# Ordering of the Vector, Scalar and Tensor engines around the weighed-rows PSUM banks in the edge convolution

A Trainium2 kernel in raw Bass, reviewed for correctness before it was run.

## The reference

~~~python
import numpy as np
import jax
import jax.numpy as jnp
def _softmax(x, axis=-1):
    return jax.nn.softmax(x, axis=axis)
def _gelu(x):
    return jax.nn.gelu(x, approximate=True)
def _silu(x):
    return jax.nn.silu(x)
def _sigmoid(x):
    return jax.nn.sigmoid(x)
def _layernorm(x, axis=-1, eps=1e-05):
    m = jnp.mean(x, axis=axis, keepdims=True)
    v = jnp.var(x, axis=axis, keepdims=True)
    return (x - m) / jnp.sqrt(v + eps)
def _scatter_add(tgt, idx, src, axis=0):
    return tgt.at[idx].add(src)
def _segment_sum(src, seg, n):
    return jax.ops.segment_sum(src, seg, n)
kernel_name = 'mk_gnn_resnorm_d4_gnn_r16_5ee241'
def setup_inputs(seed: int=0):
    np.random.seed(seed)
    _w = jnp.asarray
    def _rec_inputs():
        import jax
        import jax.numpy as jnp
        _gk = jax.random.key(seed)
        x = -0.0004402 + 1 * jax.random.normal(jax.random.fold_in(_gk, 1), (6250, 16), jnp.float32)
        src = jax.random.randint(jax.random.fold_in(_gk, 2), (200000,), 0, 6250, jnp.int32)
        dst = jnp.minimum((6250 * jax.random.uniform(jax.random.fold_in(_gk, 3), (200000,)) ** 2.0).astype(jnp.int32), 99999)
        _o = jnp.argsort(dst, stable=True)
        src = src[_o]
        dst = dst[_o]
        edge_attr_16 = -3.57403e-05 + 0.999761 * jax.random.normal(jax.random.fold_in(_gk, 12), (200000, 16), jnp.float32)
        edge_attr_8 = -5.3897e-05 + 0.999841 * jax.random.normal(jax.random.fold_in(_gk, 13), (200000, 8), jnp.float32)
        edge_type_8 = jax.random.randint(jax.random.fold_in(_gk, 15), (200000,), 0, 8, jnp.int32)
        node_vec1 = -0.00472126 + 0.997171 * jax.random.normal(jax.random.fold_in(_gk, 16), (6250, 1), jnp.float32)
        return (x, src, dst, edge_attr_16, edge_attr_8, edge_type_8, node_vec1)
    x, src, dst, edge_attr_16, edge_attr_8, edge_type_8, node_vec1 = _rec_inputs()
    def _L0_gnn_setup():
        import jax, jax.numpy as jnp
        import numpy as np
        N_NODES = 1875
        N_EDGES = 18750
        IN_FEATS = 16
        OUT_FEATS = 16
        EDGE_DIM = 16
        key = jax.random.key(seed)
        ks = jax.random.split(key, 8)
        feat = jax.random.normal(ks[0], (N_NODES, IN_FEATS), dtype=jnp.float32)
        efeat = jax.random.normal(ks[1], (N_EDGES, EDGE_DIM), dtype=jnp.float32)
        W_msg = jax.random.normal(ks[2], (EDGE_DIM, IN_FEATS * OUT_FEATS), dtype=jnp.float32) * 0.1
        b_msg = jnp.zeros((IN_FEATS * OUT_FEATS,), dtype=jnp.float32)
        W_attn = jax.random.normal(ks[3], (EDGE_DIM, IN_FEATS * OUT_FEATS), dtype=jnp.float32) * 0.1
        b_attn = jnp.zeros((IN_FEATS * OUT_FEATS,), dtype=jnp.float32)
        src = jax.random.randint(ks[4], (N_EDGES,), 0, N_NODES, dtype=jnp.int32)
        dst = jax.random.randint(ks[5], (N_EDGES,), 0, N_NODES, dtype=jnp.int32)
        return {'feat': feat, 'efeat': efeat, 'W_msg': W_msg, 'b_msg': b_msg, 'W_attn': W_attn, 'b_attn': b_attn, 'src': src, 'dst': dst}
    _L0_gnn_all = _L0_gnn_setup()
    _L0_gnn_in = {k: v for k, v in _L0_gnn_all.items() if k in ('W_msg', 'b_msg', 'W_attn', 'b_attn')}
    del _L0_gnn_all
    def _L1_gnn_setup():
        import jax, jax.numpy as jnp
        import numpy as np
        NUM_ENTITIES = 6250
        NUM_RELATIONS = 8
        NUM_CLASSES = 16
        HIDDEN = 16
        NUM_EDGES = 200000
        def rgcn_conv(x, src, dst, edge_type, W, root, bias):
            num_nodes = x.shape[0]
            x_src = x[src]
            msg = jnp.zeros((src.shape[0], W.shape[2]), x.dtype)
            for r in range(NUM_RELATIONS):
                msg = msg + jnp.where((edge_type == r)[:, None], x_src @ W[r], jnp.zeros((), x.dtype))
            cnt = jnp.zeros((num_nodes, NUM_RELATIONS), x.dtype).at[dst, edge_type].add(1.0)
            norm = 1.0 / jnp.maximum(cnt[dst, edge_type], 1.0)
            agg = jax.ops.segment_sum(msg * norm[:, None], dst, num_segments=num_nodes)
            return agg + x @ root + bias
        key = jax.random.key(seed)
        ks = jax.random.split(key, 9)
        s = 1.0 / np.sqrt(HIDDEN)
        edge_index = jax.random.randint(ks[0], (2, NUM_EDGES), 0, NUM_ENTITIES, dtype=jnp.int32)
        edge_type = jax.random.randint(ks[1], (NUM_EDGES,), 0, NUM_RELATIONS, dtype=jnp.int32)
        return {'embed': jax.random.normal(ks[2], (NUM_ENTITIES, HIDDEN), jnp.float32), 'W1': jax.random.normal(ks[3], (NUM_RELATIONS, HIDDEN, HIDDEN), jnp.float32) * s, 'root1': jax.random.normal(ks[4], (HIDDEN, HIDDEN), jnp.float32) * s, 'b1': jnp.zeros((HIDDEN,), jnp.float32), 'W2': jax.random.normal(ks[5], (NUM_RELATIONS, HIDDEN, NUM_CLASSES), jnp.float32) * s, 'root2': jax.random.normal(ks[6], (HIDDEN, NUM_CLASSES), jnp.float32) * s, 'b2': jnp.zeros((NUM_CLASSES,), jnp.float32), 'edge_index': edge_index, 'edge_type': edge_type}
    _L1_gnn_all = _L1_gnn_setup()
    _L1_gnn_in = {k: v for k, v in _L1_gnn_all.items() if k in ('W1', 'root1', 'b1', 'W2', 'root2', 'b2')}
    del _L1_gnn_all
    def _L2_gnn_setup():
        import jax, jax.numpy as jnp
        import numpy as np
        N_NODES = 6250
        N_EDGES = 200000
        D_NODE = 16
        D_EDGE = 8
        D_HIDDEN = 16
        key = jax.random.key(seed)
        ks = jax.random.split(key, 8)
        node_features = jax.random.normal(ks[0], (N_NODES, D_NODE), dtype=jnp.float32)
        edge_attr_e3nn = jax.random.normal(ks[1], (N_EDGES, D_EDGE), dtype=jnp.float32)
        node_attr_scalar_raw = jax.random.normal(ks[2], (N_NODES, 1), dtype=jnp.float32)
        W_msg_tp = jax.random.normal(ks[3], (D_NODE, D_EDGE, D_HIDDEN), dtype=jnp.float32)
        W_msg_lin = jax.random.normal(ks[4], (D_HIDDEN, D_HIDDEN), dtype=jnp.float32)
        W_upd_tp = jax.random.normal(ks[5], (D_NODE, D_HIDDEN, D_HIDDEN), dtype=jnp.float32)
        W_upd_lin = jax.random.normal(ks[6], (D_HIDDEN, D_NODE), dtype=jnp.float32)
        edge_index = jax.random.randint(ks[7], (2, N_EDGES), 0, N_NODES, dtype=jnp.int64)
        return {'node_features': node_features, 'edge_attr_e3nn': edge_attr_e3nn, 'node_attr_scalar_raw': node_attr_scalar_raw, 'W_msg_tp': W_msg_tp, 'W_msg_lin': W_msg_lin, 'W_upd_tp': W_upd_tp, 'W_upd_lin': W_upd_lin, 'edge_index': edge_index}
    _L2_gnn_all = _L2_gnn_setup()
    _L2_gnn_in = {k: v for k, v in _L2_gnn_all.items() if k in ('W_msg_tp', 'W_msg_lin', 'W_upd_tp', 'W_upd_lin')}
    del _L2_gnn_all
    def _L3_gnn_setup():
        import jax, jax.numpy as jnp
        import numpy as np
        N_NODES = 3125
        N_EDGES = 25000
        D = 16
        E_FEAT = 8
        N_LAYERS = 3
        BN_EPS = 1e-05
        def _nnconv(x, src, dst, edge_attr, ew, eb, rw, rb):
            W = (edge_attr @ ew + eb).reshape(edge_attr.shape[0], x.shape[1], rw.shape[1])
            xj = x[src]
            msg = jnp.einsum('ei,eio->eo', xj, W)
            agg = jax.ops.segment_sum(msg, dst, num_segments=x.shape[0])
            return agg + x @ rw + rb
        def _batchnorm(x, gamma, beta):
            mean = jnp.mean(x, axis=0)
            var = jnp.mean(jnp.square(x - mean), axis=0)
            return (x - mean) * jax.lax.rsqrt(var + BN_EPS) * gamma + beta
        key = jax.random.key(seed)
        ks = jax.random.split(key, 12)
        x = jax.random.normal(ks[0], (N_NODES, D), dtype=jnp.float32)
        edge_index = jax.random.randint(ks[1], (2, N_EDGES), 0, N_NODES, dtype=jnp.int64)
        edge_attr = jax.random.normal(ks[2], (N_EDGES, E_FEAT), dtype=jnp.float32)
        s = 0.1
        edge_w = jax.random.normal(ks[3], (N_LAYERS, E_FEAT, D * D), dtype=jnp.float32) * s
        edge_b = jax.random.normal(ks[4], (N_LAYERS, D * D), dtype=jnp.float32) * s
        root_w = jax.random.normal(ks[5], (N_LAYERS, D, D), dtype=jnp.float32) * s
        root_b = jax.random.normal(ks[6], (N_LAYERS, D), dtype=jnp.float32) * s
        bn_gamma = jnp.ones((N_LAYERS - 1, D), dtype=jnp.float32)
        bn_beta = jnp.zeros((N_LAYERS - 1, D), dtype=jnp.float32)
        pred_w = jax.random.normal(ks[7], (D, D), dtype=jnp.float32) * s
        pred_b = jax.random.normal(ks[8], (D,), dtype=jnp.float32) * s
        return {'x': x, 'edge_index': edge_index, 'edge_attr': edge_attr, 'edge_w': edge_w, 'edge_b': edge_b, 'root_w': root_w, 'root_b': root_b, 'bn_gamma': bn_gamma, 'bn_beta': bn_beta, 'pred_w': pred_w, 'pred_b': pred_b}
    _L3_gnn_all = _L3_gnn_setup()
    _L3_gnn_in = {k: v for k, v in _L3_gnn_all.items() if k in ('edge_w', 'edge_b', 'root_w', 'root_b', 'bn_gamma', 'bn_beta', 'pred_w', 'pred_b')}
    del _L3_gnn_all
    return {'x': x, 'src': src, 'dst': dst, 'edge_attr_16': edge_attr_16, 'edge_attr_8': edge_attr_8, 'edge_type_8': edge_type_8, 'node_vec1': node_vec1, 'L0_gnn_W_msg': _L0_gnn_in['W_msg'], 'L0_gnn_b_msg': _L0_gnn_in['b_msg'], 'L0_gnn_W_attn': _L0_gnn_in['W_attn'], 'L0_gnn_b_attn': _L0_gnn_in['b_attn'], 'L1_gnn_W1': _L1_gnn_in['W1'], 'L1_gnn_root1': _L1_gnn_in['root1'], 'L1_gnn_b1': _L1_gnn_in['b1'], 'L1_gnn_W2': _L1_gnn_in['W2'], 'L1_gnn_root2': _L1_gnn_in['root2'], 'L1_gnn_b2': _L1_gnn_in['b2'], 'L2_gnn_W_msg_tp': _L2_gnn_in['W_msg_tp'], 'L2_gnn_W_msg_lin': _L2_gnn_in['W_msg_lin'], 'L2_gnn_W_upd_tp': _L2_gnn_in['W_upd_tp'], 'L2_gnn_W_upd_lin': _L2_gnn_in['W_upd_lin'], 'L3_gnn_edge_w': _L3_gnn_in['edge_w'], 'L3_gnn_edge_b': _L3_gnn_in['edge_b'], 'L3_gnn_root_w': _L3_gnn_in['root_w'], 'L3_gnn_root_b': _L3_gnn_in['root_b'], 'L3_gnn_bn_gamma': _L3_gnn_in['bn_gamma'], 'L3_gnn_bn_beta': _L3_gnn_in['bn_beta'], 'L3_gnn_pred_w': _L3_gnn_in['pred_w'], 'L3_gnn_pred_b': _L3_gnn_in['pred_b']}
def reference(x, src, dst, edge_attr_16, edge_attr_8, edge_type_8, node_vec1, L0_gnn_W_msg, L0_gnn_b_msg, L0_gnn_W_attn, L0_gnn_b_attn, L1_gnn_W1, L1_gnn_root1, L1_gnn_b1, L1_gnn_W2, L1_gnn_root2, L1_gnn_b2, L2_gnn_W_msg_tp, L2_gnn_W_msg_lin, L2_gnn_W_upd_tp, L2_gnn_W_upd_lin, L3_gnn_edge_w, L3_gnn_edge_b, L3_gnn_root_w, L3_gnn_root_b, L3_gnn_bn_gamma, L3_gnn_bn_beta, L3_gnn_pred_w, L3_gnn_pred_b):
    import jax
    import jax.numpy as jnp
    def _L0_gnn_ref(feat, efeat, W_msg, b_msg, W_attn, b_attn, src, dst):
        import jax, jax.numpy as jnp
        import numpy as np
        N_NODES = 1875
        N_EDGES = 18750
        IN_FEATS = 16
        OUT_FEATS = 16
        EDGE_DIM = 16
        N, in_f = feat.shape
        E = efeat.shape[0]
        w_m = (efeat @ W_msg + b_msg).reshape(E, in_f, -1)
        w_a = (efeat @ W_attn + b_attn).reshape(E, in_f, -1)
        h_src = feat[src][:, :, None]
        e1 = w_m * h_src
        e2 = w_a * h_src
        seg_max = jax.ops.segment_max(e2, dst, num_segments=N)
        ex = jnp.exp(e2 - seg_max[dst])
        denom = jax.ops.segment_sum(ex, dst, num_segments=N)
        attn = ex / denom[dst]
        ft = jax.ops.segment_sum(e1 * attn, dst, num_segments=N)
        return ft.sum(axis=1)
    def _L1_gnn_ref(embed, W1, root1, b1, W2, root2, b2, edge_index, edge_type):
        import jax, jax.numpy as jnp
        import numpy as np
        NUM_ENTITIES = 6250
        NUM_RELATIONS = 8
        NUM_CLASSES = 16
        HIDDEN = 16
        NUM_EDGES = 200000
        def rgcn_conv(x, src, dst, edge_type, W, root, bias):
            num_nodes = x.shape[0]
            x_src = x[src]
            msg = jnp.zeros((src.shape[0], W.shape[2]), x.dtype)
            for r in range(NUM_RELATIONS):
                msg = msg + jnp.where((edge_type == r)[:, None], x_src @ W[r], jnp.zeros((), x.dtype))
            cnt = jnp.zeros((num_nodes, NUM_RELATIONS), x.dtype).at[dst, edge_type].add(1.0)
            norm = 1.0 / jnp.maximum(cnt[dst, edge_type], 1.0)
            agg = jax.ops.segment_sum(msg * norm[:, None], dst, num_segments=num_nodes)
            return agg + x @ root + bias
        src, dst = (edge_index[0], edge_index[1])
        h = rgcn_conv(embed, src, dst, edge_type, W1, root1, b1)
        h = jax.nn.relu(h)
        h = rgcn_conv(h, src, dst, edge_type, W2, root2, b2)
        return jax.nn.log_softmax(h, axis=1)
    def _L2_gnn_ref(node_features, edge_attr_e3nn, node_attr_scalar_raw, W_msg_tp, W_msg_lin, W_upd_tp, W_upd_lin, edge_index):
        import jax, jax.numpy as jnp
        import numpy as np
        N_NODES = 6250
        N_EDGES = 200000
        D_NODE = 16
        D_EDGE = 8
        D_HIDDEN = 16
        n_nodes = node_features.shape[0]
        row = edge_index[0]
        col = edge_index[1]
        norm_msg_tp = 1.0 / np.float32(np.sqrt(D_NODE * D_EDGE))
        norm_upd_tp = 1.0 / np.float32(np.sqrt(D_NODE * D_HIDDEN))
        norm_lin = 1.0 / np.float32(np.sqrt(D_HIDDEN))
        x_j = node_features[col]
        m = jnp.einsum('ei,ej,ijh->eh', x_j, edge_attr_e3nn, W_msg_tp) * norm_msg_tp
        m = jax.nn.silu(m)
        m = m @ W_msg_lin * norm_lin
        agg = jax.ops.segment_sum(m, row, num_segments=n_nodes)
        u = jnp.einsum('ni,nh,ihk->nk', node_features, agg, W_upd_tp) * norm_upd_tp
        u = jax.nn.silu(u)
        u = u @ W_upd_lin * norm_lin
        return node_features + u
    def _L3_gnn_ref(x, edge_index, edge_attr, edge_w, edge_b, root_w, root_b, bn_gamma, bn_beta, pred_w, pred_b):
        import jax, jax.numpy as jnp
        import numpy as np
        N_NODES = 3125
        N_EDGES = 25000
        D = 16
        E_FEAT = 8
        N_LAYERS = 3
        BN_EPS = 1e-05
        def _nnconv(x, src, dst, edge_attr, ew, eb, rw, rb):
            W = (edge_attr @ ew + eb).reshape(edge_attr.shape[0], x.shape[1], rw.shape[1])
            xj = x[src]
            msg = jnp.einsum('ei,eio->eo', xj, W)
            agg = jax.ops.segment_sum(msg, dst, num_segments=x.shape[0])
            return agg + x @ rw + rb
        def _batchnorm(x, gamma, beta):
            mean = jnp.mean(x, axis=0)
            var = jnp.mean(jnp.square(x - mean), axis=0)
            return (x - mean) * jax.lax.rsqrt(var + BN_EPS) * gamma + beta
        src, dst = (edge_index[0], edge_index[1])
        h = x
        for i in range(N_LAYERS - 1):
            h = _nnconv(h, src, dst, edge_attr, edge_w[i], edge_b[i], root_w[i], root_b[i])
            h = _batchnorm(h, bn_gamma[i], bn_beta[i])
            h = jax.nn.relu(h)
        h = _nnconv(h, src, dst, edge_attr, edge_w[-1], edge_b[-1], root_w[-1], root_b[-1])
        h = jax.nn.relu(h)
        return h @ pred_w + pred_b
    edge_index = jnp.stack([src, dst])
    x = _layernorm(x + _L0_gnn_ref(x, edge_attr_16, L0_gnn_W_msg, L0_gnn_b_msg, L0_gnn_W_attn, L0_gnn_b_attn, src, dst), axis=-1)
    x = _layernorm(x + _L1_gnn_ref(x, L1_gnn_W1, L1_gnn_root1, L1_gnn_b1, L1_gnn_W2, L1_gnn_root2, L1_gnn_b2, edge_index, edge_type_8), axis=-1)
    x = _layernorm(x + _L2_gnn_ref(x, edge_attr_8, node_vec1, L2_gnn_W_msg_tp, L2_gnn_W_msg_lin, L2_gnn_W_upd_tp, L2_gnn_W_upd_lin, edge_index), axis=-1)
    x = _layernorm(x + _L3_gnn_ref(x, edge_index, edge_attr_8, L3_gnn_edge_w, L3_gnn_edge_b, L3_gnn_root_w, L3_gnn_root_b, L3_gnn_bn_gamma, L3_gnn_bn_beta, L3_gnn_pred_w, L3_gnn_pred_b), axis=-1)
    return x
_drawn_inputs = setup_inputs
def setup_inputs(seed=0):
    import zlib
    import numpy as np
    out = dict(_drawn_inputs(seed))
    spreads = {'L0_gnn_b_msg': (0.0, 0.1),
     'L0_gnn_b_attn': (0.0, 0.1),
     'L1_gnn_b1': (0.0, 0.1),
     'L1_gnn_b2': (0.0, 0.469),
     'L3_gnn_bn_gamma': (1.0, 0.2),
     'L3_gnn_bn_beta': (0.0, 0.1)}
    factors = {'L3_gnn_root_b': 5.091}
    for name, (base, spread) in spreads.items():
        noise = np.random.default_rng([zlib.crc32(name.encode()), seed]).standard_normal(out[name].shape)
        drawn = base * np.exp(spread * noise) if base else spread * noise
        out[name] = jnp.asarray(drawn.astype(out[name].dtype))
    for name, factor in factors.items():
        out[name] = (out[name] * factor).astype(out[name].dtype)
    return out
~~~

## The kernel before

This version failed with a data race:

~~~text
PsumBankConflict: PSUM bank conflict (core 0): DVE READ(PS) and the earlier Activation READ(PS) both use PSUM bank 6, partitions 0-31, and nothing orders them: the earlier instruction is Activation instruction #1247 and engine DVE is only synchronized with Activation instructions through #1245. Two engines may not access one 2048-byte PSUM bank within the same 32-partition quadrant at the same time, reads included and whether or not their bytes overlap (here partitions 0-127 on Activation and 0-127 on DVE): the bank is one single-ported RAM per partition and the hardware does not arbitrate. On trn2 the NEFF runs to completion and NRT reports TRAINIUM_NC_ERROR_TYPE_PSUM_COLLISION (NRT_EXEC_COMPLETED_WITH_ERR, code 1004), a colliding read can return corrupted data and a colliding Activation or DVE write is mostly dropped; measured for every pairing of a PE write, an Activation read or write and a DVE read or write in one block, clean across quadrants and across banks. Order the two with a semaphore wait, or put them on different banks. (neuron-cc's scheduler fences such pairs, in a pass concourse does not run; Tile serializes the accesses to each PSUM bank.)
Prior Instruction I-15814 : ACT Activation wait:S[h_sel]>=449 out=[dt.float32@c0yg0_set+3584:[[8064, 128], [144, 4], [1, 16]]] in=[dt.float32@PS_set+3200:[[4096, 128], [256, 4], [1, 16]], 0, 1, 0] func=ActivationFunctionType.Copy  update:S[c_al]++1
[cut]
~~~

Parts that the change does not touch are left out, as marked.

~~~python
from contextlib import ExitStack
import concourse.bass as bass
from concourse import mybir
F32 = mybir.dt.float32
I32 = mybir.dt.int32
I16 = mybir.dt.int16
BF16 = mybir.dt.bfloat16
F32R = mybir.dt.float32r
ALU = mybir.AluOpType
ACT = mybir.ActivationFunctionType
X = mybir.AxisListType.X
N, D = 6250, 16
EDGES, E = 200000, 200704
NP, NJ, JT = 6272, 56, 49
CH, T = 128, 1568
C2 = D * D
U0 = 4
LASTS = 49
TB0, NB0 = 8, 196
TB, NB = 28, 56
BIG = 1e30
SKIP = 1 << 20
A7 = 784
TBC, NBC = 56, 28
NG, HG = 24, 8
NPK = TBC - NG
A9, KT = 7, 7
EPS = 1e-5
TWO = range(2)
# ... lines 30 to 45 left out
class Blk:
    def __init__(self, i, k, n, tb, u=2):
        while not isinstance(i, int) and k >= u or k < 0:
            i, k = (i + 1, k - u) if k >= u else (i - 1, k + u)
        if isinstance(i, int):
            i, k = (u * i + k) // u, (u * i + k) % u
# ... lines 52 to 84 left out
def program(nc, io, out):
    ctx = ExitStack()
    with ctx:
        def sem(name):
            return ctx.enter_context(nc.semaphore(name))
        def signal(name):
            return Signal(sem(name))
        def sb(name, shape, dt=F32, c=ctx):
            return c.enter_context(nc.sbuf_tensor(name, shape, dt))
        def dram(name, shape, dt=F32):
            return nc.dram_tensor(name, shape, dt, kind="Internal").ap()
        V, S, PE, PO, SP = nc.vector, nc.scalar, nc.tensor, nc.gpsimd, nc.sync
# ... lines 97 to 129 left out
        PS = ctx.enter_context(nc.psum_tensor("PS", [128, 8, 512], F32))
# ... lines 131 to 164 left out
        NT = (T + 127) // 128
        pT = sb("pT", [128, NT, 2, 128], I16, setup)
        wd = [min(128, T - 128 * k) for k in range(NT)]
        FULL = 128 * (NT - 1)
# ... lines 169 to 377 left out
        L = ExitStack()
# ... lines 379 to 387 left out
        M = [sb(f"M{k}", [CH, TB0, C2], F32, L) for k in range(U0)]
        ST = [sb(f"ST{k}", [CH, 2, TB0, C2], F32, L) for k in range(U0)]
        e2 = [sb(f"e2{k}", [CH, TB0, C2], F32, L) for k in TWO]
        PX = [sb(f"PX{k}", [CH, 2, TB0, C2], F32, L) for k in TWO]
# ... lines 392 to 463 left out
        def l0_tensor():
            def weigh(b, n, message):
                if not message:
                    PE.wait_ge(l_in[b.k], b.slot(32, 32))
                if due(m := b.count(4, n - 1)):
                    PE.wait_ge(l_p if message else l_e2, m)
                for r in TWO:
                    row = 32 * (2 * (n % 2) + r)
                    mm = PE.matmul(PS[0:CH, 4 * message + 2 * (n % 2) + r, 0:C2], efT[b.k][row:row + D + 1, n // 2, :],
                                   waug[row:row + D + 1, C2 * message:C2 * message + C2])
                mm.then_inc(l_wm if message else l_wa, 1)
            def body(b):
                for n in range(4):
# ... lines 477 to 493 left out
        def l0_vector():
# ... lines 495 to 505 left out
            def forward(b, q):
# ... lines 507 to 511 left out
                if due(n := b.count(TB0, q)):
                    V.wait_ge(l_fw, n)
                prev = M[b.k][:, q - 1, :] if q else M[(b.k - 1) % U0][:, TB0 - 1, :]
                V.scalar_tensor_tensor(out=M[b.k][:, q, :], in0=prev, scalar=flb[b.k][:, q, 0:1],
                                       in1=e2[b.k % 2][:, q, :], op0=ALU.add, op1=ALU.max).then_inc(l_fw, 1)
# ... lines 517 to 534 left out
            def exp_by_source(b):
                P = PX[b.k % 2]
# ... lines 537 to 549 left out
            def messages(b, n):
                ts = slice(2 * n, 2 * n + 2)
                P = PX[b.k % 2]
# ... lines 553 to 556 left out
            def sum_step(b, q):
                s, P = ST[b.k], PX[b.k % 2]
                V.wait_ge(l_p, b.count(4, q // 2 + 1))
                if q == 0:
                    V.wait_ge(l_q, b.count(1, 1))
                    V.tensor_tensor(s[:, :, 0, :], s[:, :, 0, :], P[:, :, 0, :], ALU.add).then_inc(l_s, 1)
                else:
                    V.wait_ge(l_s, b.count(TB0, q))
                    V.scalar_tensor_tensor(out=s[:, :, q, :], in0=s[:, :, q - 1, :], scalar=flb[b.k][:, q, 1:2],
# ... lines 566 to 573 left out
            def body(b):
                last = b.on(-1) if b.on(-1).exists() else None
                logits(b, 0)
                logits(b, 1)
# ... lines 578 to 648 left out
        def chain_tensor():
            for k in TWO:
                for c in range(3):
                    of = last_s[:, c - 1, 128 * k:128 * k + 128] if c else last_m[:, 128 * k:128 * k + 128]
                    PE.transpose(PS[:, c, 0:CH], of, ident[0:CH, 0:CH]).then_inc(*t2v.up())
                PE.wait_ge(*v2t.next(3))
# ... lines 655 to 719 left out
        L = ExitStack()
# ... lines 721 to 818 left out
        L = ExitStack()
# ... lines 820 to 935 left out
        every = sb("every_weight", [128, 9, D], F32)
        gi = sb("gi", [128, 8], F32)
        s_agg = sem("aggregated")
        s_row, every_up, wide_up = signal("table_rows_stored"), signal("every_weight_loaded"), signal("weights_spread")
        tab_ps, tab_up = signal("table_rows"), signal("table_rows_copied")
        s_src, bst_done = signal("sources_loaded"), signal("sources_split")
        iota_up, before_ps, patch_in, patch_up, patch_out = (signal("iota"), signal("sums_before"), signal("patches_got"),
                                                             signal("patches"), signal("patches_put"))
        def conv_constants_pool():
            PO.iota(pick[:, :], pattern=[[128, KT]], base=0, channel_multiplier=1,
                    allow_small_or_imprecise_dtypes=True).then_inc(*iota_up.up())
            PO.iota(gi[:, :], pattern=[[1, 8]], base=0, channel_multiplier=0,
                    allow_small_or_imprecise_dtypes=True).then_inc(*iota_up.up())
        def conv_constants_vector():
            V.wait_ge(*iota_up.next(2))
            V.tensor_tensor(gi[:, :], gi[:, :], group_mask[:, :], ALU.mult).then_inc(*vd.up())
            V.wait_ge(*vd.now())
            V.tensor_reduce(pick_row[:, :], gi[:, :], X, ALU.add).then_inc(*vd.up())
        conv_constants_pool()
        conv_constants_vector()
        def split_vector(x):
            big_ = tn[:, 0:JT, :].rearrange("p (a c) f -> p c a f", c=KT)
            src_ = x[:, 0:JT, :].rearrange("p (a c) f -> p c a f", c=KT)
            V.wait_ge(*vd.now())
            V.tensor_scalar(tn[:, 0:JT, :], x[:, 0:JT, :], 4097.0, None, ALU.mult).then_inc(*vd.up())
            V.wait_ge(*vd.now())
            V.tensor_tensor(agg[:, 0:JT, :], tn[:, 0:JT, :], x[:, 0:JT, :], ALU.subtract).then_inc(*vd.up())
            V.wait_ge(*vd.now())
            V.tensor_tensor(tn[:, 0:JT, :], tn[:, 0:JT, :], agg[:, 0:JT, :], ALU.subtract).then_inc(*vd.up())
            V.wait_ge(*vd.now())
            for c in range(KT):
                V.tensor_copy(parts[:, 0, c, :].rearrange("p (a f) -> p a f", a=A9), big_[:, c, :, :]).then_inc(*vd.up())
                V.tensor_tensor(parts[:, 1, c, :].rearrange("p (a f) -> p a f", a=A9), src_[:, c, :, :],
                                big_[:, c, :, :], ALU.subtract).then_inc(*vd.up())
            V.wait_ge(*vd.now())
        def expand_sync(R, table, rows, weights, always):
            for q in range(8):
                SP.dma_start(every[D * q:D * q + D, 0:8, :], weights).then_inc(*every_up.up(16))
                if always is not None:
                    SP.dma_start(every[D * q:D * q + D, 8, :], always).then_inc(*every_up.up(16))
            for k in range(7):
                n = min(JT - 8 * k, 8)
                SP.wait_ge(*tab_up.next())
                SP.nop(nofuse=True)
                SP.dma_start(table.rearrange("(j p) f -> p j f", p=128)[:, 8 * k:8 * k + n, :],
                             rows[:, 8 * k:8 * k + n, :]).then_inc(*s_row.up(16))
            SP.wait_ge(*s_row.now())
        def expand_vector(R, wide, rows):
            V.wait_ge(*every_up.next(16 * 8 * (R - 7)))
            for q in range(8):
                V.tensor_scalar(wide[:, q, :], every[:, 0:R, :].rearrange("p r o -> p (r o)"),
                                group_mask[:, q:q + 1], None, ALU.mult).then_inc(*wide_up.up())
            turn_vector()
            for k in range(7):
                at = 4 * (k % 2)
                V.wait_ge(*tab_ps.next())
                V.tensor_copy(rows[:, 8 * k:8 * k + 8, :].rearrange("p (q s) n -> p q (s n)", s=2),
                              PS[:, at:at + 4, 0:2 * R * D]).then_inc(*tab_up.up())
        def expand_tensor(R, x, wide):
            turn_tensor(x)
            PE.wait_ge(*wide_up.next(8))
            PE.wait_ge(*xT_up.next())
            for k in range(7):
                at = 4 * (k % 2)
                if k > 1:
                    PE.wait_ge(tab_up.sem, tab_up.given - 7 + k - 1)
                for q in range(4):
                    mm = PE.matmul(PS[:, at + q, 0:2 * R * D], xT[:, 128 * k:128 * k + 128],
                                   wide[:, 2 * q:2 * q + 2, :].rearrange("p s n -> p (s n)"))
                mm.then_inc(*tab_ps.up())
        def expand_nodes(name, x, weights, always=None, split=True):
            R = 9 if always is not None else 8
            table = table9 if always is not None else table8
            L = ExitStack()
            wide = sb(f"{name}wide", [128, 8, R * D], F32, L)
            rows = sb(f"{name}rows", [128, NJ, R * D], F32, L)
            expand_vector(R, wide, rows)
            expand_sync(R, table, rows, weights, always)
            expand_tensor(R, x, wide)
            if split:
                split_vector(x)
            nc.all_engine_barrier()
            L.close()
        c_ix, c_co, c_st = pair("c_ix"), pair("c_co"), pair("c_st")
        h_ra, h_rb = pair("h_ra"), pair("h_rb")
        c_ix, c_co, c_st, h_ra, h_rb = ([Since(x) for x in two_] for two_ in (c_ix, c_co, c_st, h_ra, h_rb))
        c_sc, c_pr, c_al, c_tr, c_msg = (Since(sem(n)) for n in ("c_sc", "c_pr", "c_al", "c_tr", "c_msg"))
        c_kp, c_cr, c_run, c_tp = (Since(sem(n)) for n in ("c_kp", "c_cr", "c_run", "c_tp"))
        h_oh, h_cv, h_g, h_mk, h_sel = (Since(sem(n)) for n in ("h_oh", "h_cv", "h_pg", "h_mk", "h_sel"))
        c_gs = [[Since(x) for x in pair(n)] for n in ("c_typed_rows", "c_rows")]
        LOOP = dict(n=NBC, tb=TBC)
        def conv(no, name, edge, both=False):
            L = ExitStack()
            R = 9 if both else 8
            Y0 = 0 if both else NG
            NSC, NTR = (6, 13) if both else (0, 6)
            index_c = src_c if both else typed
            table = table9 if both else table8.rearrange("n (r o) -> (n r) o", o=D)
            ix = [sb(f"{name}ix{k}", [CH, NG], I32, L) for k in TWO]
            co = [sb(f"{name}co{k}", [CH, TBC - Y0, 8], F32, L) for k in TWO]
            yr = None if both else [sb(f"{name}yr{k}", [CH, NG, D], F32, L) for k in TWO]
            yg = [sb(f"{name}yg{k}", [CH, TBC - Y0, R * D], F32, L) for k in TWO]
            run = [sb(f"{name}run{k}", [CH, D, TBC], F32, L) for k in TWO]
            turned = [sb(f"{name}turned{k}", [CH, TBC, D], F32, L) for k in TWO]
            kp = [sb(f"{name}kp{k}", [CH, D, TBC], F32, L) for k in TWO]
            hb = [sb(f"{name}hb{k}", [128, KT, 1024], BF16, L) for k in TWO]
            hot_ = [sb(f"{name}hot{k}", [128, KT, 512], F32R, L) for k in TWO]
            ra = [sb(f"{name}ra{k}", [128, 2048], I16, L) for k in TWO]
            rb2 = [sb(f"{name}rb{k}", [128, 2048], I16, L) for k in TWO]
            mx = [dstf[0:A9 * D, 512 * k:512 * k + 512] for k in TWO]
            c_g = c_gs[both]
            sums_c = sums[0:E, :].rearrange("(p t) f -> p t f", p=CH)
            def groups(b, more):
                return b.count(HG, more)
            def some(b, first, n):
                return bass.ds(b.i * (2 * TBC) + b.k * TBC + first, n)
            def weighed(q):
                bank = (6, 0)[q % 2]
                return PS[:, bank:bank + 2, :].rearrange("p g (t c) -> p (g t) c", c=256)
            def conv_sync():
                def rows(b, half, from_):
                    return from_[some(b, NG + 16 * half, 16), :].rearrange("(a t) c -> a (t c)", a=1).to_broadcast([128, 2048])
                def load_low(b, half):
                    if due(n := b.on(-1).count(4 * KT, 2 * KT * half + 2 * KT)):
                        SP.wait_ge(*h_oh.at(n))
                        SP.nop(nofuse=True)
                    SP.dma_start(rb2[half][:, :], rows(b, half, pick_b)).then_inc(h_rb[half].sem, 16)
                def load_high(b, half):
                    if due(n := groups(b.on(-1), 4 * half + 4)):
                        SP.wait_ge(*h_mk.at(n))
                        SP.nop(nofuse=True)
                    SP.dma_start(ra[half][:, :], rows(b, half, pick_a)).then_inc(h_ra[half].sem, 16)
                def load_ix(b):
                    if due(n := b.slot(16 * NG, 0)):
                        SP.wait_ge(*c_g[b.k].at(n))
                        SP.nop(nofuse=True)
                    SP.dma_start(ix[b.k][:, :], index_c[:, some(b, 0, NG)]).then_inc(c_ix[b.k].sem, 16)
                def load_co(b):
                    if due(n := groups(b.on(-2), HG)):
                        SP.wait_ge(*c_pr.at(n))
                        SP.nop(nofuse=True)
                        if both:
                            SP.wait_ge(*c_sc.at(b.on(-2).count(NSC, NSC)))
                            SP.nop(nofuse=True)
                    SP.dma_start(co[b.k][:, :, :], edge[:, some(b, Y0, TBC - Y0), :]).then_inc(c_co[b.k].sem, 16)
                def store_sums(b):
                    SP.wait_ge(*c_tp.at(b.count(1, 1)))
                    SP.nop(nofuse=True)
                    SP.dma_start(sums_c[:, b.cols(), :], turned[b.k][:, :, :]).then_inc(c_st[b.k].sem, 16)
                def first(b):
                    for half in TWO:
                        load_low(b, half)
                        load_high(b, half)
                    for k in TWO:
                        load_ix(b.on(k))
                        load_co(b.on(k))
                    for half in TWO:
                        load_low(b.on(1), half)
                        load_high(b.on(1), half)
                def body(b):
                    more = b.on(2).exists()
                    if more:
                        load_ix(b.on(2))
                        load_low(b.on(2), 0)
                    if b.on(-1).exists():
                        store_sums(b.on(-1))
                    if more:
                        load_co(b.on(2))
                        load_high(b.on(2), 0)
                        load_low(b.on(2), 1)
                        load_high(b.on(2), 1)
                loop(SP, body, **LOOP, first=first, last=store_sums)
                for k in TWO:
                    SP.wait_ge(*c_st[k].at(16 * NBC // 2))
            def conv_pool():
                def gather(b):
                    PO.wait_ge(*c_ix[b.k].at(b.slot(16, 16)))
                    PO.nop(nofuse=True)
                    if due(n := b.on(-2).count(2, 2)):
                        PO.wait_ge(*c_msg.at(n))
                        PO.nop(nofuse=True)
                    for q in range(NG):
                        to = yg[b.k][:, q, :] if both else yr[b.k][:, q, :]
                        PO.indirect_dma_start(to, None, table, bass.IndirectOffsetOnAxis(ap=ix[b.k][:, q:q + 1], axis=0))\
                            .then_inc(c_g[b.k].sem, 16)
                loop(PO, gather, **LOOP)
            def conv_tensor():
                def pick_rows(b, q, m0, m1):
                    if m0 == 0:
                        PE.wait_ge(*h_cv.at(groups(b, q + 1)))
                        if due(m := groups(b, q - 1)):
                            PE.wait_ge(*h_mk.at(m))
                    for m in range(m0, m1):
                        mm = PE.matmul(PS[0:A9 * D, 4 + q % 2, :], parts[:, m % 2, m // 2, :],
                                       hot_[q % 2][:, m // 2, :], start=(m == 0), stop=(m == 2 * KT - 1))
                    if m1 == 2 * KT:
                        mm.then_inc(h_g.sem, 1)
                def weigh_rows(b, q):
                    PE.wait_ge(*h_mk.at(groups(b, q + 1)))
                    if due(n := groups(b, q - 1)):
                        PE.wait_ge(*c_pr.at(n))
                        if both:
                            PE.wait_ge(*c_al.at(n))
                    for r in range(4):
                        mm = PE.matmul(weighed(q)[:, r, 0:R * D], mx[q % 2][:, 128 * r:128 * r + 128],
                                       every[0:A9 * D, 0:R, :].rearrange("p r o -> p (r o)"))
                    mm.then_inc(h_sel.sem, 1)
                def steps(nx, b):
                    for q in range(HG):
                        if nx:
                            pick_rows(nx, q, 0, 9)
                        if q:
                            if nx:
                                weigh_rows(nx, q - 1)
                        elif b:
                            weigh_rows(b, HG - 1)
                        if nx:
                            pick_rows(nx, q, 9, 2 * KT)
                def first(b):
                    steps(b, None)
                def body(b):
                    steps(b.on(1) if b.on(1).exists() else None, b)
                loop(PE, body, **LOOP, first=first)
            def conv_scalar():
                def widen(b, q):
                    S.wait_ge(*h_oh.at(b.count(4 * KT, KT * (q // 2) + KT)))
                    if due(n := groups(b, q - 1)):
                        S.wait_ge(*h_g.at(n))
                    at = 512 * (q % 2)
                    S.activation(hot_[q % 2][:, :, :], hb[q // 2 % 2][:, :, at:at + 512], ACT.Copy).then_inc(h_cv.sem, 1)
                def copy_always(b, q):
                    if both:
                        S.wait_ge(*h_sel.at(groups(b, q + 1)))
                        if due(n := b.on(-2).count(2, 2)):
                            S.wait_ge(*c_msg.at(n))
                        S.activation(yg[b.k][:, NG + 4 * q:NG + 4 * q + 4, 8 * D:], weighed(q)[:, :, 8 * D:9 * D], ACT.Copy)\
                            .then_inc(c_al.sem, 1)
                def keeps(b):
                    if due(n := b.on(-2).count(1, 1)):
                        S.wait_ge(*c_run.at(n))
                    S.activation(kp[b.k][:, :, 1:], bc(keep[:, some(b, 1, TBC - 1)], D, 1), ACT.Copy).then_inc(c_kp.sem, 1)
                def turn(b):
                    S.wait_ge(*c_run.at(b.count(1, 1)))
                    if due(n := b.slot(16, 0)):
                        S.wait_ge(*c_st[b.k].at(n))
                    S.activation(turned[b.k][:, :, :], run[b.k][:, :, :].rearrange("p f t -> p t f"), ACT.Copy)\
                        .then_inc(c_tp.sem, 1)
                def steps(nx, b):
                    for p in range(HG):
                        if p < HG - 1:
                            if nx:
                                widen(nx, p + 1)
                        elif nx and nx.on(1).exists():
                            widen(nx.on(1), 0)
                        if p == 0 and b:
                            copy_always(b, HG - 1)
                        if p == 1 and b and b.on(-1).exists():
                            turn(b.on(-1))
                        if p == 2 and b:
                            keeps(b)
                        if p and nx:
                            copy_always(nx, p - 1)
                def first(b):
                    widen(b, 0)
                    steps(b, None)
                def body(b):
                    steps(b.on(1) if b.on(1).exists() else None, b)
                loop(S, body, **LOOP, first=first, last=turn)
            def conv_vector():
                def one_hot(b, j, c):
                    if j > 3:
                        b, j = b.on(1), j - 4
                    if not b.exists():
                        return
                    if c == 0:
                        if j % 2 == 0:
                            V.wait_ge(*h_rb[j // 2].at(b.count(16, 16)))
                        if due(n := groups(b, 2 * j - 2)):
                            V.wait_ge(*h_cv.at(n))
                    V.tensor_scalar(hb[j % 2][:, c, :], rb2[j // 2][:, 1024 * (j % 2):1024 * (j % 2) + 1024], pick[:, c:c + 1], None,
                                    ALU.is_equal).then_inc(h_oh.sem, 1)
                def one_hots(nx, p, n):
                    if nx and n < 3 + p % 2:
                        one_hot(nx, (p + 3) // 2 if p % 2 else (p + 2) // 2, n if p % 2 else 4 + n)
                def mask(b, q):
                    if q % 4 == 0:
                        V.wait_ge(*h_ra[q // 4].at(b.count(16, 16)))
                    V.wait_ge(*h_g.at(groups(b, q + 1)))
                    if due(n := groups(b, q - 1)):
                        V.wait_ge(*h_sel.at(n))
                    V.scalar_tensor_tensor(out=mx[q % 2][:, :], in0=ra[q // 4][0:A9 * D, 512 * (q % 4):512 * (q % 4) + 512],
                                           scalar=pick_row[0:A9 * D, 0:1], in1=PS[0:A9 * D, 4 + q % 2, :],
                                           op0=ALU.is_equal, op1=ALU.mult).then_inc(h_mk.sem, 1)
                def scale_picked(b, q):
                    V.wait_ge(*h_sel.at(groups(b, q + 1)))
                    if q == 0:
                        V.wait_ge(*c_co[b.k].at(b.slot(16, 16)))
                        if due(n := b.on(-2).count(2, 2)):
                            V.wait_ge(*c_msg.at(n))
                    ts = slice(NG - Y0 + 4 * q, NG - Y0 + 4 * q + 4)
                    V.tensor_tensor(yg[b.k][:, ts, 0:8 * D].rearrange("p t (r o) -> p t r o", r=8),
                                    weighed(q)[:, :, 0:8 * D].rearrange("p t (r o) -> p t r o", r=8),
                                    bc(co[b.k][:, ts, :], D, 3), ALU.mult).then_inc(c_pr.sem, 1)
                def scale_gathered(b, n):
                    ts = slice(4 * n, 4 * n + 4)
                    V.wait_ge(*c_g[b.k].at(b.slot(16 * NG, 64 * n + 64)))
                    if n == 0:
                        V.wait_ge(*c_co[b.k].at(b.slot(16, 16)))
                    prods = yg[b.k][:, ts, 0:8 * D].rearrange("p t (r o) -> p t r o", r=8)
                    V.tensor_tensor(prods, prods, bc(co[b.k][:, ts, :], D, 3), ALU.mult).then_inc(c_sc.sem, 1)
                def halve(b, ts, width):
                    y = yg[b.k]
                    V.tensor_tensor(y[:, ts, 0:width], y[:, ts, 0:width], y[:, ts, width:2 * width], ALU.add)\
                        .then_inc(c_tr.sem, 1)
                def by_feature(b, ts):
                    return run[b.k][:, :, ts].rearrange("p f t -> p t f")
                def run_free(b):
                    if due(n := b.on(-2).count(1, 1)):
                        V.wait_ge(*c_tp.at(n))
                    if due(n := b.on(-1).count(1, 1)):
                        V.wait_ge(*c_cr.at(n))
                def add_both(b, k):
                    y = yg[b.k]
                    if k < 6:
                        scale_gathered(b, k)
                    elif k < 13:
                        n = k - 6
                        if n < 3:
                            V.wait_ge(*c_sc.at(b.count(NSC, 2 * n + 2)))
                        else:
                            V.wait_ge(*c_pr.at(groups(b, 2 * n - 4)))
                        halve(b, slice(8 * n, 8 * n + 8), 4 * D)
                    elif k < 17:
                        n = k - 13
                        V.wait_ge(*c_tr.at(b.count(NTR, (14 * n + 21) // 8)))
                        halve(b, slice(14 * n, 14 * n + 14), 2 * D)
                    elif k < 19:
                        n = k - 17
                        V.wait_ge(*c_tr.at(b.count(NTR, 9 + 2 * n)))
                        halve(b, slice(28 * n, 28 * n + 28), D)
                    elif k < 21:
                        n = k - 19
                        V.wait_ge(*c_tr.at(b.count(NTR, 12 + n)))
                        if n == 0:
                            run_free(b)
                        else:
                            V.wait_ge(*c_al.at(groups(b, HG)))
                        ts = slice(28 * n, 28 * n + 28)
                        V.tensor_tensor(by_feature(b, ts), y[:, ts, 0:D], y[:, ts, 8 * D:], ALU.add).then_inc(c_msg.sem, 1)
                    elif k == 21:
                        carry_in(b)
                    elif k == 22:
                        by_destination(b)
                def add_typed(b, k):
                    y = yg[b.k]
                    if k == 0:
                        V.wait_ge(*c_g[b.k].at(b.slot(16 * NG, 16 * NG)))
                        run_free(b)
                        V.tensor_tensor(by_feature(b, slice(0, NG)), yr[b.k][:, :, :], bc(norm[:, some(b, 0, NG)], D, 2),
                                        ALU.mult).then_inc(c_msg.sem, 1)
                    elif k < 5:
                        V.wait_ge(*c_pr.at(groups(b, 2 * k)))
                        halve(b, slice(8 * k - 8, 8 * k), 4 * D)
                    elif k < 7:
                        n = k - 5
                        V.wait_ge(*c_tr.at(b.count(NTR, 2 + 2 * n)))
                        halve(b, slice(16 * n, 16 * n + 16), 2 * D)
                    elif k == 7:
                        V.wait_ge(*c_tr.at(b.count(NTR, 6)))
                        V.tensor_tensor(by_feature(b, slice(NG, TBC)), y[:, :, 0:D], y[:, :, D:2 * D], ALU.add)\
                            .then_inc(c_msg.sem, 1)
                    elif k == 8:
                        carry_in(b)
                    elif k == 9:
                        by_destination(b)
                def carry_in(b):
                    V.wait_ge(*c_msg.at(b.count(2, 2)))
                    if due(n := b.count(1, 0)):
                        V.wait_ge(*c_run.at(n))
                    V.scalar_tensor_tensor(out=run[b.k][:, :, 0], in0=run[1 - b.k][:, :, TBC - 1], scalar=keep[:, some(b, 0, 1)],
                                           in1=run[b.k][:, :, 0], op0=ALU.mult, op1=ALU.add).then_inc(c_cr.sem, 1)
                def by_destination(b):
                    V.wait_ge(*c_cr.at(b.count(1, 1)))
                    V.wait_ge(*c_kp.at(b.count(1, 1)))
                    sums_ = run[b.k][:, :, :].rearrange("p f t -> p (f t)")
                    V.tensor_tensor_scan(sums_, kp[b.k][:, :, :].rearrange("p f t -> p (f t)"), sums_, 0.0, ALU.mult, ALU.add)\
                        .then_inc(c_run.sem, 1)
                def steps(nx, b):
                    for p in range(HG):
                        one_hots(nx, p, 0)
                        if b:
                            if both:
                                add_both(b, 3 * p)
                            else:
                                add_typed(b, p)
                        one_hots(nx, p, 1)
                        if b and both:
                            add_both(b, 3 * p + 1)
                        one_hots(nx, p, 2)
                        if nx:
                            mask(nx, p)
                        if b and both:
                            add_both(b, 3 * p + 2)
                        one_hots(nx, p, 3)
                        if p == 0:
                            if b:
                                scale_picked(b, HG - 1)
                        elif nx:
                            scale_picked(nx, p - 1)
                    if b and not both:
                        add_typed(b, 8)
                        add_typed(b, 9)
                def first(b):
                    for c in range(KT):
                        one_hot(b, 0, c)
                    for c in range(4):
                        one_hot(b, 1, c)
                    steps(b, None)
                def body(b):
                    steps(b.on(1) if b.on(1).exists() else None, b)
                loop(V, body, **LOOP, first=first)
            for k in TWO:
                V.memset(run[k][:, :, :], 0.0).then_inc(*vd.up())
                V.memset(kp[k][:, :, 0:1], 0.0).then_inc(*vd.up())
            V.wait_ge(*vd.now())
            conv_sync()
            conv_pool()
            conv_tensor()
            conv_scalar()
            conv_vector()
            for of in c_ix + c_co + c_st:
                of.base += 16 * NBC // 2
            for of in h_ra + h_rb:
                of.base += 16 * NBC
            for of in c_g:
                of.base += 16 * NG * NBC // 2
            for of, per in ((c_sc, NSC), (c_pr, HG), (c_al, HG * both), (c_tr, NTR), (c_msg, 2), (c_kp, 1), (c_cr, 1), (c_run, 1),
                            (c_tp, 1), (h_oh, 4 * KT), (h_cv, HG), (h_g, HG), (h_mk, HG), (h_sel, HG)):
                of.base += per * NBC
            nc.all_engine_barrier()
# ... lines 1376 to 1400 left out
        def conv_by_source():
            L = ExitStack()
            G = TB // 4
# ... lines 1404 to 1484 left out
            def m_scalar():
                def body(b):
# ... lines 1487 to 1495 left out
                    for n in range(3):
                        if n:
                            S.wait_ge(c_m3, b.count(2, n))
                        else:
                            S.wait_ge(c_ms, b.count(4, 1))
                        S.activation(m3[b.k][:, :, n, :], ms[:, :, :], ACT.Copy).then_inc(c_ms, 1)
                loop(S, body, NB, TB)
            def m_vector():
# ... lines 1504 to 1538 left out
                def body(b):
                    pv_ = b.on(-1) if b.on(-1).exists() else None
                    masks(b)
                    for q in range(G):
# ... lines 1543 to 1662 left out
        def update_vector_1():
# ... lines 1664 to 1666 left out
            for j in range(0, NJ, 2):
                V.wait_ge(*vd.now())
                V.tensor_tensor(zu[:, :].rearrange("p (j i h) -> p j i h", j=2, i=D),
                                bc(xn[:, j:j + 2, :], D, 3), bc(agg[:, j:j + 2, :], D, 2), ALU.mult).then_inc(*v2t.up())
                V.wait_ge(*t2v.next(2 if j else 1))
                V.tensor_copy(zuT[:, :, :].rearrange("p a c -> p (a c)"), PS[:, 0, :]).then_inc(*v2t.up())
            V.wait_ge(*t2v.next())
# ... lines 1674 to 1751 left out
        for n in range(3):
            expand_nodes(f"e3{n}", h3, io["L3_gnn_edge_w"][n, :, :].rearrange("j (i o) -> i j o", i=D),
                         io["L3_gnn_edge_b"][n, :].rearrange("(i o) -> i o", i=D))
            conv(2 + n, f"c{n}", ea8_c, both=True)
            times_sync(io["L3_gnn_root_w"][n, :, :])
            row_sync(io["L3_gnn_root_b"][n, :])
# ... lines 1758 to 1792 left out
NAMES = ['x', 'src', 'dst', 'edge_attr_16', 'edge_attr_8', 'edge_type_8',
# ... lines 1794 to 1798 left out
def kernel(**inputs):
# ... lines 1800 to 1805 left out
    for name in NAMES:
# ... lines 1807 to 1816 left out
        if name == "dst":
            lasts = np.ascontiguousarray(arr[31::32].reshape(CH, LASTS))
            arrays["in_dst_lasts"] = lasts
            io["dst_lasts"] = nc.dram_tensor("in_dst_lasts", lasts.shape, mybir.dt.from_np(lasts.dtype), kind="ExternalInput").ap()
        arrays["in_" + name] = arr
        io[name] = nc.dram_tensor("in_" + name, arr.shape, mybir.dt.from_np(arr.dtype), kind="ExternalInput").ap()
    out = nc.dram_tensor("out", (N, D), F32, kind="ExternalOutput").ap()
# ... lines 1824 to 1827 left out
~~~

## The change

In the convolution that also adds an always-on weight, the Vector engine scales eight column groups of each weighed PSUM result while the Scalar engine copies the ninth. The change makes these two reads take turns: `copy_always` now waits for the scaling of its own group through `c_pr`. The Tensor engine then needs one wait before it rewrites the banks, on `c_al` in this form and on `c_pr` in the typed form. The Scalar engine's separate wait on `c_msg` is dropped because the scaling already stands behind it.

~~~diff
--- before.py
+++ after.py
@@ -1132,11 +1132,9 @@
                         mm.then_inc(h_g.sem, 1)
                 def weigh_rows(b, q):
                     PE.wait_ge(*h_mk.at(groups(b, q + 1)))
                     if due(n := groups(b, q - 1)):
-                        PE.wait_ge(*c_pr.at(n))
-                        if both:
-                            PE.wait_ge(*c_al.at(n))
+                        PE.wait_ge(*(c_al if both else c_pr).at(n))
                     for r in range(4):
                         mm = PE.matmul(weighed(q)[:, r, 0:R * D], mx[q % 2][:, 128 * r:128 * r + 128],
                                        every[0:A9 * D, 0:R, :].rearrange("p r o -> p (r o)"))
                     mm.then_inc(h_sel.sem, 1)
@@ -1164,11 +1162,9 @@
                     at = 512 * (q % 2)
                     S.activation(hot_[q % 2][:, :, :], hb[q // 2 % 2][:, :, at:at + 512], ACT.Copy).then_inc(h_cv.sem, 1)
                 def copy_always(b, q):
                     if both:
-                        S.wait_ge(*h_sel.at(groups(b, q + 1)))
-                        if due(n := b.on(-2).count(2, 2)):
-                            S.wait_ge(*c_msg.at(n))
+                        S.wait_ge(*c_pr.at(groups(b, q + 1)))
                         S.activation(yg[b.k][:, NG + 4 * q:NG + 4 * q + 4, 8 * D:], weighed(q)[:, :, 8 * D:9 * D], ACT.Copy)\
                             .then_inc(c_al.sem, 1)
                 def keeps(b):
                     if due(n := b.on(-2).count(1, 1)):
~~~

## The check

The check is the build for the chip, then a run in the instruction-level simulator with its race detector on. The run must end, and the outputs must be finite and agree with the reference within bounds. The ways it can end:

A. it passes
B. a data race: two accesses to the same memory (SBUF, PSUM or DRAM) that nothing orders, a PSUM bank conflict among them
C. a semaphore race: a wait that different increments can meet, or an increment or clear that is not ordered with a wait and can change what the wait sees
D. deadlock or hang: instructions wait on each other for ever, whether the build finds the cycle, the simulator stops, or the run times out
E. NaN or inf turns up in an output or on the way
F. wrong values: finite, but they differ from the reference by more than the check allows
G. a read of memory that was never written or still holds another tile's data, or an access out of bounds
H. the build refuses the kernel: no space, an operand or instruction that the hardware rules do not allow, or a check of the builder such as low-precision accumulation
I. the chip stops the program with an error

## The review, before the run

**The reported conflict, banks 6-7 and 0-1.** PE writes them in `weigh_rows`. DVE reads columns 0:128 in `scale_picked`, and ACT reads 128:144 in `copy_always`. The old ACT wait was on `h_sel`, the same event DVE waits for, so both could read at once.

The new order for group q is a chain:
- PE increments `h_sel`, and DVE scales and increments `c_pr`.
- ACT waits `c_pr.at(groups(b, q + 1))`, copies, and increments `c_al`.
- PE's `weigh_rows(q+2)` waits `c_al` at `groups(b, q+1)`, which implies that both reads of q are over.

DVE's next read of the same banks is group q+2. It waits for the `h_sel` of that `weigh_rows`, so it also follows ACT's copy of q. Groups q and q+1 use different bank pairs. HG is 8, so the parity carries over between blocks.

**Other PSUM.** `pick_rows` writes banks 4 and 5, only DVE's `mask` reads them, and PE waits `h_mk` for q-2. ACT never touches them. Each weighed bank (6-7 and 0-1) takes two single, non-accumulating matmuls at columns 0 and 256, so clearing written-bits loses no sum.

**The dropped `c_msg` wait.** ACT overwrites `yg[b.k][..., 8*D:]`, last read by DVE in block b-2. DVE waits `c_msg.at(n)` for b-2 at q == 0 of `scale_picked`, before any `c_pr` of block b. ACT therefore inherits that order. The DVE write (columns 0:128) and the ACT write (128:144) are disjoint, and the gather fills only t below 24.

**Reading the copied column.** `add_both` at k = 19 reads t 24..27 with no `c_al` wait of its own. DVE has passed `scale_picked(b, 7)`, whose `weigh_rows(b, 7)` waited for six `c_al` of b, so copy 0 is complete. At k = 20 DVE waits for all eight.

**Deadlock.** ACT now sits in step p until DVE's `scale_picked(nx, p-1)` at the end of DVE step p, so DVE must need nothing that ACT issues later.
- `one_hot` at odd p waits for `h_cv` p+1, that is `widen(p)`, issued in ACT step p-1.
- `mask(p)` needs `pick_rows(p)`, which needs `widen(p)`. The second half of that pick follows `weigh_rows(p-1)`, which needs `copy_always(p-3)` from ACT step p-2. That copy needs `scale_picked(p-3)` from DVE step p-2.
- At p = 0, `copy_always(b, 7)` waits for `scale_picked(b, 7)`. DVE first does `mask(nx, 0)`, which needs `widen(nx, 0)`, issued in the previous body. PE's `weigh_rows(b, 7)` needs copy 5 of b, also in the previous body.
- DVE's `c_tp`, `c_kp` and `c_al` waits at p = 6 and 7 name `turn(b-2)`, `keeps(b)` and `copy_always(b, 7)`, all placed earlier on ACT.
- First block: the q = 0 and 1 waits on `c_al` are not due. Last block: `nx` is None, and ACT's only copy has its scale in the same step.

**Counts.** `c_pr` rises 8 per block, 224 per conv, the same as `h_sel`, and its base advances equally. `c_al` advances by `HG * both`. The typed form keeps its old `c_pr` wait, and its `copy_always` does nothing. Each semaphore has one incrementing engine, and an all-engine barrier separates convs.

**Shapes, uninitialised reads and numerics.** The halvings are 7 + 4 + 2 = 13 = NTR, and each wait covers its range of t. The change moves no data and alters no arithmetic. No new read of unwritten memory appears.

**Least trust.** The order of ACT and PE now rests on transitive waits, which a detector that joins clocks accepts. The earlier run stopped at `h_sel>=449`, the first group of the first conv of this form. The rest of the last layer, including its normalisation, was therefore not exercised by that run.

A 80%, B 7%, C 2%, D 3%, E 1%, F 5%, G 1%, H 1%, I 0%.

Forecast: A.

## The result

The version failed with a semaphore race.

~~~text
SemaphoreRace: DVE (I-16213) waits for semaphore $224 c_rows0 >= 64, which can be met by Pool (I-14156) (incremented it to 16), Pool (I-14159) (incremented it to 32), Pool (I-14162) (incremented it to 48), Pool (I-14165) (incremented it to 64) and also by Pool (I-14216) (incremented it to 336), Pool (I-14219) (incremented it to 352), Pool (I-14222) (incremented it to 368), Pool (I-14225) (incremented it to 384): on hardware the wait may pass after either.
~~~

## The repair

A later version passed the same check. Against the failing version:

~~~diff
--- before.py
+++ after.py
@@ -1228,20 +1228,20 @@
                         V.wait_ge(*c_co[b.k].at(b.slot(16, 16)))
                         if due(n := b.on(-2).count(2, 2)):
                             V.wait_ge(*c_msg.at(n))
                     ts = slice(NG - Y0 + 4 * q, NG - Y0 + 4 * q + 4)
                     V.tensor_tensor(yg[b.k][:, ts, 0:8 * D].rearrange("p t (r o) -> p t r o", r=8),
                                     weighed(q)[:, :, 0:8 * D].rearrange("p t (r o) -> p t r o", r=8),
                                     bc(co[b.k][:, ts, :], D, 3), ALU.mult).then_inc(c_pr.sem, 1)
                 def scale_gathered(b, n):
                     ts = slice(4 * n, 4 * n + 4)
-                    V.wait_ge(*c_g[b.k].at(b.slot(16 * NG, 64 * n + 64)))
                     if n == 0:
+                        V.wait_ge(*c_g[b.k].at(b.slot(16 * NG, 16 * NG)))
                         V.wait_ge(*c_co[b.k].at(b.slot(16, 16)))
                     prods = yg[b.k][:, ts, 0:8 * D].rearrange("p t (r o) -> p t r o", r=8)
                     V.tensor_tensor(prods, prods, bc(co[b.k][:, ts, :], D, 3), ALU.mult).then_inc(c_sc.sem, 1)
                 def halve(b, ts, width):
                     y = yg[b.k]
                     V.tensor_tensor(y[:, ts, 0:width], y[:, ts, 0:width], y[:, ts, width:2 * width], ALU.add)\
                         .then_inc(c_tr.sem, 1)
                 def by_feature(b, ts):
                     return run[b.k][:, :, ts].rearrange("p f t -> p t f")
~~~

## Why

The fault is in `scale_gathered`, which the change does not touch. It takes the gathered rows four at a time and waits for each step with `V.wait_ge(*c_g[b.k].at(b.slot(16 * NG, 64 * n + 64)))`.

The Pool issues the gathers back to back in `for q in range(NG)`. Each carries `.then_inc(c_g[b.k].sem, 16)` on the same semaphore. NG is 24, so one block raises it by 24 × 16 = 384. Nothing in that loop makes one gather wait for another, so up to 24 are in flight on one counter.

The numbers in the message fit the first block exactly. In this form `c_g` is the untyped pair, named `c_rows`, still at base 0 in the first conv that uses it. For block 0 and n = 0 the target is 64. The Pool instructions that bring the count to 16, 32, 48 and 64 are gathers 1 to 4. The numbers step by three, so I-14216 is twenty gathers after I-14156: it is gather 21, and 21 × 16 = 336. I-14225 is gather 24, at 384.

The wait means "gathers 1 to 4 have landed", but the counter only says that 64 units have arrived. Increments of gathers 21 to 24 could supply them as well, and that is the ambiguity the tool reports.

The same weakness holds for n = 1 to 4, with targets 128 to 320. Only n = 5 waits for 384, which needs all 24. `add_typed` waits for `16 * NG` at once, which fits the two earlier convs raising no complaint.

The fault was there before the change. The earlier run stopped at `h_sel>=449`, the first group of the first conv of this form. `copy_always` for that group is issued in `first(b)`. `add_both` does not run there, because `steps(b, None)` passes no finished block. The first `scale_gathered` belongs to the first loop body. Once the PSUM reads were ordered, the run reached it.

The repair deletes the stepped wait and puts `V.wait_ge(*c_g[b.k].at(b.slot(16 * NG, 16 * NG)))` under `if n == 0:`. This cures the fault. All 24 gathers must be complete before the count can reach 384.

No gather of a later block can fill it either. `gather` waits on `c_msg` for block b-2 before it issues, and the Vector engine gives those increments only after the scaling. The steps n = 1 to 5 need no wait, since they follow n = 0 on the same engine. The price is that scaling no longer starts while later gathers are in flight.

The `c_co` wait and the rest of the hunk are only context. The PSUM changes in `weigh_rows` and `copy_always` have nothing to do with this message. The repair leaves them in place and the later version passed, so they hold under this check.

The evidence does not settle why the checker names gathers 21 to 24 rather than others, nor whether a run on hardware would land them out of order.

## On a chip

Yes, it could do harm. The Trainium skill's page "DMA: Bandwidth & Descriptors" says that for a DMA issued from the Pool each of the 16 DMA engines posts its own +1, and that a shared counter can be filled by a later DMA's early completions, with stale data seen on trn2. By the code, DVE could then scale `yg` rows that have not landed, and a late gather would overwrite the product, giving wrong values with no error.

## The review in hindsight

The PSUM analysis was sound, but the forecast of A was wrong, and C had been given 2%. The step that failed was in the counts: "Each semaphore has one incrementing engine, and an all-engine barrier separates convs." One issuing engine was taken as enough. That holds for compute instructions that complete in order, but not for 24 DMAs in flight on one counter.

`c_g` does not appear in the review at all; the gather is mentioned only as filling t below 24. The printed code was enough. `gather` adds 16 twenty-four times to `c_g[b.k].sem`, and `scale_gathered` waits for `64 * n + 64`, a partial total for every n below 5. `add_typed`, in the same function, waits for the full `16 * NG`.

The review did observe that the earlier run stopped at the first group of the first conv of this form, so what followed was unexercised. It then pointed to the layer's normalisation. Untried code much closer to the stopping point was the printed `add_both` path, whose first call is `scale_gathered`.

## What to carry to other kernels

When several DMAs in flight increment one semaphore, a wait for less than their full total does not say which of them have landed. Multiply out the increments that can be outstanding and compare them with each wait, even when a single engine issues all of them. When a change removes the first reported fault, review the untouched code that the earlier run never reached as closely as the changed lines.
